# A change to a kernel

A Trainium2 kernel in raw Bass. Each change is traced through the code before it is run; then its result is given, and at the end why.

## The inputs

From the reference program:

~~~python
kernel_name = 'mk_prb_d1_jaxref_r4_e2324d'
_drawn_inputs = setup_inputs
def setup_inputs(seed: int=0):
    np.random.seed(seed)
    _w = jnp.asarray
    def _L0_attn_setup():
        import jax, jax.numpy as jnp
        import numpy as np
        import math
        N_HEADS = 16
        DIM = 256
        B, S = (2, 512)
        def _split_heads(x, n_heads):
            b, s, d = x.shape
            dh = d // n_heads
            return x.reshape(b, s, n_heads, dh).transpose(0, 2, 1, 3)
        key = jax.random.key(seed)
        ks = jax.random.split(key, 9)
        std = 0.02
        inp = {'query': jax.random.normal(ks[0], (B, S, DIM), dtype=jnp.float32), 'mask': jnp.ones((B, S), dtype=jnp.int64), 'q_w': jax.random.normal(ks[1], (DIM, DIM), dtype=jnp.float32) * std, 'q_b': jnp.zeros((DIM,), dtype=jnp.float32), 'k_w': jax.random.normal(ks[2], (DIM, DIM), dtype=jnp.float32) * std, 'k_b': jnp.zeros((DIM,), dtype=jnp.float32), 'v_w': jax.random.normal(ks[3], (DIM, DIM), dtype=jnp.float32) * std, 'v_b': jnp.zeros((DIM,), dtype=jnp.float32), 'out_w': jax.random.normal(ks[4], (DIM, DIM), dtype=jnp.float32) * std, 'out_b': jnp.zeros((DIM,), dtype=jnp.float32)}
        return inp
    _L0_attn_in = _L0_attn_setup()
    def _L0_ffn_setup():
        import jax, jax.numpy as jnp
        import numpy as np
        FP8_MAX = 448.0
        def quant_fp8(x):
            amax = jnp.max(jnp.abs(x)).astype(jnp.float32)
            scale = jnp.minimum(FP8_MAX / jnp.maximum(amax, 1e-12), FP8_MAX)
            x_fp8 = jnp.clip(x * scale, -FP8_MAX, FP8_MAX).astype(jnp.float8_e4m3fn)
            return (x_fp8, 1.0 / scale)
        key = jax.random.key(seed)
        k1, k2, k3 = jax.random.split(key, 3)
        B, S, IN, OUT = (4, 2048, 256, 256)
        input = jax.random.normal(k1, (B, S, IN), dtype=jnp.float32)
        bound = 1.0 / np.sqrt(IN)
        weight = jax.random.uniform(k2, (OUT, IN), dtype=jnp.float32, minval=-bound, maxval=bound)
        bias = jax.random.uniform(k3, (OUT,), dtype=jnp.float32, minval=-bound, maxval=bound)
        return {'input': input, 'weight': weight, 'bias': bias}
    _L0_ffn_in = _L0_ffn_setup()
    _d = {'L0_attn_query': _L0_attn_in['query'], 'L0_attn_mask': _L0_attn_in['mask'], 'L0_attn_q_w': _L0_attn_in['q_w'], 'L0_attn_q_b': _L0_attn_in['q_b'], 'L0_attn_k_w': _L0_attn_in['k_w'], 'L0_attn_k_b': _L0_attn_in['k_b'], 'L0_attn_v_w': _L0_attn_in['v_w'], 'L0_attn_v_b': _L0_attn_in['v_b'], 'L0_attn_out_w': _L0_attn_in['out_w'], 'L0_attn_out_b': _L0_attn_in['out_b'], 'L0_ffn_weight': _L0_ffn_in['weight'], 'L0_ffn_bias': _L0_ffn_in['bias']}
    _x0 = _d['L0_attn_query']
    _d['L0_attn_query'] = jax.random.normal(jax.random.fold_in(jax.random.key(seed), 1), (1, 4096, 256), dtype=_x0.dtype)
    del _x0
    return _d
def setup_inputs(seed=0):
    import zlib
    import numpy as np
    out = dict(_drawn_inputs(seed))
    spreads = {'L0_attn_q_b': (0.0, 0.8),
     'L0_attn_k_b': (0.0, 0.8),
     'L0_attn_v_b': (0.0, 0.316),
     'L0_attn_out_b': (0.0, 0.1)}
    factors = {'L0_attn_q_w': 8.0, 'L0_attn_k_w': 8.0, 'L0_attn_v_w': 8.0}
    for name, (base, spread) in spreads.items():
        noise = np.random.default_rng([zlib.crc32(name.encode()), seed]).standard_normal(out[name].shape)
        drawn = base * np.exp(spread * noise) if base else spread * noise
        out[name] = jnp.asarray(drawn.astype(out[name].dtype))
    for name, factor in factors.items():
        out[name] = (out[name] * factor).astype(out[name].dtype)
    return out
~~~

## The kernel

This version passes the check below. Parts that the changes do not touch are left out, as marked.

~~~python
from contextlib import ExitStack
import concourse.bass as bass
from concourse import mybir
ALU = mybir.AluOpType
ACT = mybir.ActivationFunctionType
AX = mybir.AxisListType
F32 = mybir.dt.float32
BF16 = mybir.dt.bfloat16
F16 = mybir.dt.float16
I32 = mybir.dt.int32
P = 128
HEADS = 16
EPS = 1e-5
FP8_MAX = 448.0
FP8_MIN_NORMAL = 2.0 ** -6
ROUND_TO_3_BITS = 1.5 * 2.0 ** 20
LARGEST_ROUNDED = FP8_MAX + 256.0 * ROUND_TO_3_BITS
EXPONENT_BITS = 0x7F800000
FRACTION = 2.0 ** 23
PARTS = 2
Q_TERMS = (0, 0, 1)
K_TERMS = (0, 1, 0)
TERMS = len(Q_TERMS)
GROUPS = 2
GROUP = 64
OVERFLOW_MARGIN = 2.0 ** 10
HEADROOM = 40.0
ROW_WEIGHT = 2.0 ** 15
TWO_ROW_WEIGHTS = 2.0 ** 113 * (1.0 + 0x7800 / 2.0 ** 23)
HEADROOM_ROW = 5.0
TWO_HEADROOMS = 2.0 ** 11 * (1.0 + 0x4500 / 2.0 ** 23)
Q_LIMIT = 2.0 ** 12
K_LIMIT = 2.0 ** 14
QK_SCALE = 2.0 ** 10
SMALLEST_BOUND = 16.0
LOG2E = 1.4426950408889634
MANTISSA_BITS = 0x007FFFFF
EXP_BIAS = 127.0
EXP_SHIFT = -EXP_BIAS / LOG2E
CURVE_ROOT = -1.00001524 * FRACTION
CURVE_SLOPE = 5.89161538 * FRACTION
CURVE_BASE = 22.8639511 * FRACTION ** 2
CURVE_SCALE = 0.0134250815 * FRACTION ** -3
WIDE = 2
BUFS = 3
RING = 16
VCOLS = 32
def program(nc, x, wq, bq, wk, bk, wv, bv, wo, bo, wf, bf, out):
    _, S, D = x.shape
    DH = D // HEADS
    KD = D // P
    NT = S // P
    CHUNK = 512
    CT = CHUNK // P
    NCH = S // CHUNK
    QB = 4
    UQ = QB * CHUNK
    UNITS = S // UQ
    KT = S // P
    STEPS = UNITS * KT
    UT = UQ // P
    KROWS = TERMS * DH
    STACK = KROWS + PARTS
    UG = UQ // GROUPS
    GT = UG // P
    LOADS = 16 * GROUPS * TERMS
    BLOCKS = P // (PARTS * UT)
    ROW_LOADS = 16 * PARTS * QB
    ALL_ROW_LOADS = 16 * GROUPS * PARTS * BLOCKS
    PAIRS = KT * QB // WIDE
    D_PAIRS = ((KT // 2 - 1, 0), (KT // 2 - 1, 1), (KT - 1, 0), (KT - 1, 1), (KT - 2, 0), (KT - 2, 1))
# ... lines 72 to 78 stand in the diff
    LATE_AT = (33, 63)
    LATE_UNITS = 16
    LATE = LATE_UNITS * len(LATE_AT)
    LATE_COLS = CHUNK // 2
# ... lines 83 to 89 stand in the diff
    AE = PAIRS - D_BLOCKS
    HE, HD = UNITS * AE, UNITS * D_BLOCKS
    SLOTS = RING // WIDE
    SAMPLED = VCOLS
    KEY_TILES = P // VCOLS
    SCALE = float(DH) ** -0.5
    UNIT = LOG2E * FRACTION
    NORM = float(D) ** 0.5
    TO_EXP = SCALE / QK_SCALE
    assert HEADROOM / TO_EXP / ROW_WEIGHT == HEADROOM_ROW
    assert (KD, UNITS, DH, KROWS, RING % WIDE, GROUPS, WIDE) == (2, 2, 16, 48, 0, 2, 2)
    q_dram = nc.dram_tensor("q_parts", [PARTS, HEADS * DH, S], F16, kind="Internal").ap()
    k_dram = nc.dram_tensor("k_parts", [PARTS, HEADS * DH, S], F16, kind="Internal").ap()
    den_dram = nc.dram_tensor("denominators", [KD, UNITS, HEADS // KD, UQ], F32, kind="Internal").ap()
    rden_dram = nc.dram_tensor("reciprocals", [KD, UNITS, HEADS // KD, UQ], F32, kind="Internal").ap()
    xnT_dram = nc.dram_tensor("xnT_copy", [P, KD, S], F32, kind="Internal").ap()
    with ExitStack() as ctx:
        def sb(name, shape, dt=F32):
            return ctx.enter_context(nc.sbuf_tensor(name, shape, dt))
        def sem(name):
            return ctx.enter_context(nc.semaphore(name))
        x_all = sb("x_all", [P, NT, D])
        xn_all = sb("xn_all", [P, NT, D])
        ctxT = xn_all.rearrange("p t d -> p (t d)").rearrange("p (k u t x) -> p k u t x", k=KD, u=UNITS, t=UT)
        ctx_out = [sb(f"ctx_out{i}", [P, CHUNK]) for i in range(UNITS)]
        v_all = sb("v_all", [P, NT, D])
        d_probs = sb("d_probs", [P, QB * CHUNK])
        w_sb = {n: sb(f"w_{n}", [P, KD, D]) for n in "of"}
        for at, n in enumerate("qkv"):
            w_sb[n] = d_probs[:, at * KD * D:(at + 1) * KD * D].rearrange("p (k n) -> p k n", k=KD)
        qk_bias = sb("qk_bias", [P, 2, KD])
        bv_sb = d_probs[:, 3 * KD * D:].rearrange("p (t d) -> p t d", t=2)
        bo_sb = sb("bo_sb", [P, 2, D])
        bf_sb = sb("bf_sb", [P, 2, D])
        ident = sb("ident", [P, P])
        ones = sb("ones", [P, 1])
        table_pad = sb("table_pad", [P, 1])
        stats = sb("stats", [P, 8, 6])
        ln = sb("ln", [P, 6, 8])
        amax = sb("amax", [P, 2, NCH + 1])
        amax_all = sb("amax_all", [P, 2])
        fscale = sb("fscale", [P, 2, 4])
        out_scale = sb("out_scale", [P, 1])
        powers = sb("powers", [P, HALF])
        bits = sb("bits", [P, HALF])
        q_st = sb("q_st", [P, S // GROUPS], F16)
        k_st = sb("k_st", [P, S], F16)
        v_st = sb("v_st", [P, KT, VCOLS])
        probs = sb("probs", [P, RING * CHUNK])
        xnT_words = KD * CHUNK
        xnT = [probs[:, n * xnT_words:(n + 1) * xnT_words].rearrange("p (k c) -> p k c", k=KD) for n in range(NCH)]
        mcol = sb("mcol", [P, UT])
        mpart = sb("mpart", [P, S // CHUNK])
        neg = sb("neg", [P, PARTS, UT], F16)
        neg_full = sb("neg_full", [P, UT])
        neg_row = sb("neg_row", [P, PARTS * UT], F16)
        w_max = sb("w_max", [P, 2 * PARTS])
        w_top = sb("w_top", [2 * PARTS, 1])
        w_diag = sb("w_diag", [2 * PARTS, 2 * PARTS])
        ones_rows = sb("ones_rows", [2 * PARTS, P])
        bounds = sb("bounds", [P, 2])
        part_scale = sb("part_scale", [P, 2])
        k_wanted = sb("k_wanted", [P, 1])
        scale_ok = sb("scale_ok", [P, 1])
        product = sb("product", [P, 1])
        to_exp = sb("to_exp", [P, 1])
        to_bits = sb("to_bits", [P, 1])
        headroom = sb("headroom", [P, 1])
        o_sb = sb("o_sb", [P, CHUNK])
        o_junk = sb("o_junk", [P, CHUNK])
        o_inf = sb("o_inf", [P, UNITS * HEADS])
        o_zero = sb("o_zero", [P, UNITS * HEADS])
        rden = sb("rden", [P, UT])
        all_ok = sb("all_ok", [P, 2])
        flag = sb("flag", [1, 1], I32)
        xq = w_sb["f"][:, :, :].rearrange("p k n -> p (k n)")
# ... lines 166 to 171 left out
        LATE_FROM = 6 * PARTS * CHUNK
        late_parts = [part_words[:, LATE_FROM + i * PARTS * LATE_COLS:LATE_FROM + (i + 1) * PARTS * LATE_COLS]
                      .rearrange("p (a c) -> p a c", a=PARTS) for i in range(LATE_BUFS)]
        late_x = sb("late_x", [P, len(LATE_AT), KD, LATE_COLS])
        late_w = sb("late_w", [P, 2, KD, P])
        rden_rows = late_x.rearrange("p i k c -> p i (k c)")
        dens = late_w.rearrange("p i k c -> p i (k c)")[:, :, 0:P]
        w8T = sb("w8T", [P, KD, D], BF16)
        y_early = [late_w[:, i, 1, :].bitcast(BF16) for i in range(2)]
        y_sb = [t.bitcast(BF16)[:, 0:CHUNK] for t in (powers, bits)]
        o_out = [qt[0], qt[1], powers[:, CHUNK:HALF], bits[:, CHUNK:HALF]]
        banks = ctx.enter_context(nc.psum_tensor("banks", [P, 8, CHUNK], F32))
        misc = banks[:, 7, :]
        x_in = [sem(f"x_in{i}") for i in range(5)]
        q_scaled = sem("q_scaled")
        w_in = {n: sem(f"w_in_{n}") for n in "qkvof"}
        qk_bias_in = sem("qk_bias_in")
        v_bias_in = sem("v_bias_in")
        of_bias_in = sem("of_bias_in")
        fills = sem("fills")
        w_max_ready = sem("w_max_ready")
        w_max_turned = sem("w_max_turned")
        w_top_ready = sem("w_top_ready")
        w_top_shared = sem("w_top_shared")
        scale_chain = sem("scale_chain")
        scale_ready = sem("scale_ready")
        consts = sem("consts")
        ln_chain = sem("ln_chain")
        var_ready = sem("var_ready")
        root_ready = sem("root_ready")
        xn_first = sem("xn_first")
        xn_ready = sem("xn_ready")
        amax_part = sem("amax_part")
        amax_ready = sem("amax_ready")
        amax_shared = sem("amax_shared")
        turned = sem("turned")
        xT_ready = sem("xT_ready")
        xT_saved = [sem(f"xT_saved{i}") for i in range(2)]
        qk_done = sem("qk_done")
        late_w_ready = sem("late_w_ready")
        late_x_in = [sem(f"late_x_in{i}") for i in range(len(LATE_AT))]
        late_hi = sem("late_hi")
        late_ready = sem("late_ready")
        late_saved = [sem(f"late_saved{i}") for i in range(LATE_BUFS)]
        den_in = [sem(f"den_in{i}") for i in range(UNITS)]
        rden_ready = sem("rden_ready")
        rden_saved = sem("rden_saved")
        rden_in = [sem(f"rden_in{i}") for i in range(2)]
        ctx_scaled = sem("ctx_scaled")
        hi_done = sem("hi_done")
        lo_done = sem("lo_done")
        parts_saved = [sem(f"parts_saved{i}") for i in range(4)]
        v_mm = sem("v_mm")
        v_done = sem("v_done")
        flag_ok = sem("flag_ok")
        flag_sum = sem("flag_sum")
        flag_ready = sem("flag_ready")
        pass2_end = sem("pass2_end")
        ctx_saved = [sem(f"ctx_saved{i}") for i in range(UNITS)]
        ffn_done = sem("ffn_done")
        proj_done = sem("proj_done")
        OUT_BUFS = len(o_out)
        y_done = sem("y_done")
        biased = sem("biased")
        added = sem("added")
        x_again = sem("x_again")
        bias_again = sem("bias_again")
        out_ready = sem("out_ready")
        out_saved = [sem(f"out_saved{i}") for i in range(OUT_BUFS)]
        xq_in = sem("xq_in")
        xq_used = sem("xq_used")
        quant_chain = sem("quant_chain")
        GROUPS_OUT = NT // CT
        OUT_ORDER = [g for u in range(UNITS) for g in range(GROUPS_OUT) if g % UNITS == u]
        FLAG_AT = 5
# ... lines 247 to 253 stand in the diff
                return OUT_ORDER[i], i + 1
            return (EARLY // CT, 0) if i == FFN_AT else (None, None)
        def out_terms(again, g):
            return range(KD) if again or g * CT >= EARLY else range(KD - 1, KD)
        SUMS_FROM, BACKLOG, D_DELAY = 6, 2, 11
        class Layout:
            def __init__(self, d_at, max_at=None, late_at=()):
                self.d_at, self.max_at, self.late_at = d_at, max_at, late_at
                order, pairs = [], [(kt, j) for kt in range(KT) for j in range(QB // WIDE) if (kt, j) not in D_PAIRS]
                for p in range(PAIRS + (max_at is not None) + len(late_at)):
                    if p == max_at:
                        order.append(None)
                    elif p in late_at:
                        order.append(late_at.index(p))
                    elif p in d_at:
                        order.append(D_PAIRS[d_at.index(p)])
                    else:
                        order.append(pairs.pop(0))
                self.order = order
                self.places = len(order)
                scored = [(p, pair) for p, pair in enumerate(order) if isinstance(pair, tuple)]
                self.place = {pair: p for p, pair in scored}
                self.a_places = [p for p, pair in scored if pair not in D_PAIRS]
                self.a_index = {p: a for a, p in enumerate(self.a_places)}
                self.takes = [p for p in range(self.places) if p not in self.a_index]
                self.from_half_1 = min(p for p, pair in scored if pair[0] >= KT // 2)
                self.half_0_read = max(p for p, pair in scored if pair[0] < KT // 2)
                self.first_read = max(p for p, pair in scored if pair[0] == 0)
                ready = {kt: max(self.place[kt, j] + (D_DELAY if (kt, j) in D_PAIRS else BUFS)
                                 for j in range(QB // WIDE)) for kt in range(KT)}
                self.sum_rows = sorted(range(KT), key=lambda kt: (ready[kt], kt))
                self.sum_at = {kt: at for at, kt in enumerate(self.sum_rows)}
                self.summed = [1 + max(self.sum_at[kt] for kt in range(half * (KT // 2), (half + 1) * (KT // 2)))
                               for half in range(2)]
                left = list(range(KT))
                self.sums_at = {}
                p = SUMS_FROM
                while left:
                    now = [at for at in left if ready[self.sum_rows[at]] <= p]
                    take = now[0:1] if (p - SUMS_FROM) % 2 == 0 or len(now) > BACKLOG or p > self.places else []
                    self.sums_at[p] = take
                    left = left[len(take):]
                    p += 1
                self.last_sums = p - 1
        class Pass:
            def __init__(self, tag, full):
                self.full = full
                self.q_in = [sem(f"{tag}_q_in{i}") for i in range(2)]
                self.k_first = sem(f"{tag}_k_first")
                self.k_in = [sem(f"{tag}_k_in{i}") for i in range(2)]
                self.row_in = [sem(f"{tag}_row_in{i}") for i in range(2)]
                self.v_in = [sem(f"{tag}_v_in{i}") for i in range(2)]
                self.st_done = sem(f"{tag}_st_done")
                self.exp_done = sem(f"{tag}_exp_done")
                self.pv_done = sem(f"{tag}_pv_done")
                self.acc_free = sem(f"{tag}_acc_free")
                self.misc_full = sem(f"{tag}_misc_full")
                self.misc_free = sem(f"{tag}_misc_free")
                self.row_ready = sem(f"{tag}_row_ready")
                self.max_half = sem(f"{tag}_max_half")
                self.chain = sem(f"{tag}_chain")
                self.d_chain = sem(f"{tag}_d_chain")
                self.d_taken = sem(f"{tag}_d_taken")
                self.d_ready = sem(f"{tag}_d_ready")
                self.ctx_ready = sem(f"{tag}_ctx_ready")
                self.max_links = 3 + UT if full else 3
                self.sum_links = 2 if full else 1
                self.head_links = UNITS * (self.max_links + self.sum_links)
                self.links_0 = 0 if full else self.max_links
                self.max_jobs = UT * (S // CHUNK) if full else 1
# ... lines 324 to 332 stand in the diff
                    self.places_before.append(self.places_before[-1] + lay.places)
                    self.takes_before.append(self.takes_before[-1] + len(lay.takes))
                self.head_places = UNITS * self.layouts[0].places if full else None
                self.head_takes = UNITS * len(self.layouts[0].takes) if full else None
                self.all_takes = HEADS * self.head_takes if full else self.takes_before[-1]
                lays = self.layouts if full else [lay for pair in self.layouts for lay in pair if lay]
                self.summed = [max(lay.summed[half] for lay in lays) for half in range(2)]
            def layout(self, h, u):
# ... lines 341 to 347 stand in the diff
                return self.places_before[h * UNITS + u]
            def take_0(self, h, u):
                if self.full:
                    return h * self.head_takes + (u * len(self.layouts[0].takes) + D_0)
                return D_0 + self.takes_before[h * UNITS + u]
        SAVES, CTX_0, D_0, NORM_LINKS = 16 * QB, 1, 1, 4
        first = Pass("a", False)
        second = Pass("b", True)
        LO_0, SAVED_0, V_0 = 4, 16, 4
        CONSTS, FILLS = 4, 4
        EXP_0 = 2 * HE
        PV_0 = STEPS
        ACC_0 = 1
        def bank_of(o, par):
            return banks[:, 2 + 2 * par + o, :]
        def buffer_of(o, par):
            return 2 * par + o
        FIRST_Q, FIRST_MAX = 5, 6
        LARGEST_AT = ((), (), (), (0,), (1, 2), (3, 4, 5, 6), (7,), ())
        LAST_V_AT = {2: (0, 1), 3: (2,), 4: (3,)}
        def late_item(i):
            if i < LATE // 2:
                o, par, i = i % 2, 0, i // 2
            else:
                o, par, i = 1 - (i - LATE // 2) // (LATE // 4), 1, i % (LATE // 4)
            return o, 2 * (i // 2) + par, i % 2
        def sums_before_reuse(c, h, a):
            if c.full:
                if a < SLOTS:
                    return h * STEPS + PV_0
                u, a = divmod(a - SLOTS, AE)
            else:
                n, a = divmod(h * HE + a - SLOTS, AE)
                if n < 0:
                    return PV_0
                h, u = divmod(n, UNITS)
            lay = c.layout(h, u)
            return h * STEPS + (PV_0 + u * KT + lay.sum_at[lay.order[lay.a_places[a]][0]] + 1)
        SCALES = KD * UNITS * QB
        FIRST_SCALED = HEADS // KD * UNITS + 1
        def scales_loaded(h, u):
            n = h * UNITS + u - FIRST_SCALED
            if h == HEADS - 1:
                return range(SCALES // KD + 2 * u, SCALES // KD + 2 + 6 * u)
            return (n + 1,) if -1 <= n < SCALES // KD - 1 else ()
        def scaled_part(i):
            k, i = divmod(i, SCALES // KD)
            g = OUT_ORDER[i] if k else i
            return k, g % UNITS, g // UNITS
        def heads_scaled(k):
            return HEADS // KD - (k == KD - 1)
        def span(start, count):
            return slice(start, start + count) if isinstance(start, int) else bass.ds(start, count)
        tok = "(t p) d -> p t d"
        x_v = x.rearrange("b s d -> (b s) d").rearrange(tok, p=P)
        out_v = out.rearrange("b s d -> (b s) d").rearrange(tok, p=P)
        block = ctx.enter_context(nc.Block())
        def load_q(eng, c, head, u):
            rows = bass.ds(head * DH, DH)
            for i_term, i in enumerate(Q_TERMS):
                src = q_dram[i, rows, u * UQ:(u + 1) * UQ].rearrange("r (c g x) -> g r c x", g=GROUPS,
                                                                     x=UG // CT)
                for g in range(GROUPS):
                    at = g * GROUP + i_term * DH
                    eng.dma_start(q_st[at:at + DH, u * UG:(u + 1) * UG].rearrange("r (c x) -> r c x", x=UG // CT),
                                 src[g]).then_inc(c.q_in[u], 16)
        def all_rows(k, u):
            heads = (k + 1) * (HEADS // KD)
            return heads * 2 * SAVES - (SAVES if heads == HEADS else 0)
        def save_dens(eng, k, row, u, done):
            for qb in range(QB):
                cols = slice(qb * VCOLS, (qb + 1) * VCOLS)
                to = den_dram[k, u, row:row + 1, :].rearrange("o (t x) -> o t x", x=P)[:, :, cols]
                eng.dma_start(to, ctx_out[u][qb * VCOLS + DH:qb * VCOLS + DH + 1, :].rearrange(
                    "v (t x) -> v t x", x=VCOLS)).then_inc(done, 16)
        def load_dens(eng, k, u):
            count = heads_scaled(k)
            eng.wait_ge(ctx_saved[u], (k * (HEADS // KD) + count) * 2 * SAVES)
            eng.dma_start(dens[0:count * DH, u, :], den_dram[k, u, 0:count].rearrange("h (p c) -> (h p) c", c=P)
                          ).then_inc(den_in[u], 16)
        def save_reciprocals(eng, k, u):
            count = heads_scaled(k)
            eng.wait_ge(rden_ready, k * UNITS + u + 1)
            eng.dma_start(rden_dram[k, u, 0:count].rearrange("h (p c) -> (h p) c", c=P), dens[0:count * DH, u, :]
                          ).then_inc(rden_saved, 16)
        def share_reciprocals(eng, i):
            k, u, part = scaled_part(i)
            eng.wait_ge(rden_saved, 16 * (k + 1) * UNITS)
            if i >= 2:
                eng.wait_ge(ctx_scaled, i - 1)
            src = rden_dram[k, u][:, part * CHUNK:(part + 1) * CHUNK]
            for g in range(heads_scaled(k)):
                eng.dma_start(rden_rows[g * DH:(g + 1) * DH, i % 2, :], src[g, :].partition_broadcast(DH)
                             ).then_inc(rden_in[i % 2], 16)
        def shared_count(i):
            uses = [heads_scaled(scaled_part(j)[0]) for j in range(i % 2, i + 1, 2)]
            return 16 * sum(uses)
        @block.sync
        def _(sp):
            wn = {"q": wq, "k": wk, "v": wv, "o": wo, "f": wf}
            def load_w(n):
                sp.dma_start(w_sb[n][:, :, :], wn[n].rearrange("(k p) n -> p k n", p=P)).then_inc(w_in[n], 16)
            def load_x(t0, t1, s):
                sp.dma_start(x_all[:, t0:t1, :], x_v[:, t0:t1, :]).then_inc(s, 16)
            for t in range(0, CT, 2):
                load_x(t, t + 2, x_in[0])
            load_w("q")
            load_w("k")
            for i, b in enumerate((bq, bk)):
                sp.dma_start(qk_bias[:, i, :], b.rearrange("(k p) -> p k", p=P),
                             allow_slow_non_contiguous=True).then_inc(qk_bias_in, 16)
            def load_chunks(positions, s):
                for m in positions:
                    load_x(CHUNK_AT[m] * CT, (CHUNK_AT[m] + 1) * CT, s)
            load_chunks((1,), x_in[1])
            load_chunks((2, 3), x_in[2])
            for s, n in ((lo_done, LO_0), (v_done, V_0)):
                sp.sem_inc(s, n)
            for i in range(4):
                sp.sem_inc(parts_saved[i], SAVED_0)
            for c in (first, second):
                sp.sem_inc(c.exp_done, EXP_0)
                sp.sem_inc(c.pv_done, PV_0)
                sp.sem_inc(c.acc_free, ACC_0)
                sp.sem_inc(c.d_taken, D_0)
                sp.sem_inc(c.ctx_ready, CTX_0)
            load_w("v")
            for i in range(2):
                sp.dma_start(bv_sb[:, i, :], bv.partition_broadcast(P)).then_inc(v_bias_in, 16)
            load_chunks((4, 5), x_in[3])
            load_chunks((6, 7), x_in[4])
            load_w("f")
            load_w("o")
            for t, b in ((bo_sb, bo), (bf_sb, bf)):
                for i in range(2):
                    sp.dma_start(t[:, i, :], b.partition_broadcast(P)).then_inc(of_bias_in, 16)
            def save_parts(m):
                n = CHUNK_AT[m]
                cols = span(n // 2 * CHUNK + n % 2 * UQ, CHUNK)
                for o in range(2):
                    sp.wait_ge(lo_done, m * 2 + (LO_0 + o + 1))
                    i = buffer_of(o, m % 2)
                    sp.dma_start((q_dram, k_dram)[o][:, 0:P, cols].rearrange("a r c -> r a c"), parts[i][:, :, :]
                                 ).then_inc(parts_saved[i], 16)
            def save_turned(m):
                sp.wait_ge(xT_ready, m * 2 + 2)
                sp.dma_start(xnT_dram[:, :, span(CHUNK_AT[m] * CHUNK, CHUNK)], xnT[m]).then_inc(xT_saved[m // (NCH // 2)], 16)
            def load_k(c, head, piece):
                rows = bass.ds(head * DH, DH)
                cols = (slice(P, S // 2), slice(S // 2, S), slice(0, P))[piece]
                for i_term, i in enumerate(K_TERMS):
                    for g in range(GROUPS):
                        at = g * GROUP + i_term * DH
                        sp.dma_start(k_st[at:at + DH, cols], k_dram[i, rows, cols]
                                     ).then_inc((*c.k_in, c.k_first)[piece], 16)
            def load_rows(c, u, count):
                sp.wait_ge(c.row_ready, count)
                for i in range(PARTS):
                    for g in range(GROUPS):
                        at = g * GROUP + KROWS + i
                        for j in range(QB // GROUPS):
                            r0 = (QB // GROUPS * g + j) * PARTS * UT + i * UT
                            to = q_st[at:at + 1, u * UG + j * CHUNK:u * UG + (j + 1) * CHUNK]
                            sp.dma_start(to.rearrange("o (t x) -> o t x", x=PARTS * UT), neg_row[r0:r0 + UT, :]
                                         ).then_inc(c.row_in[u], 16)
            def load_all_rows(c, u, count):
                sp.wait_ge(c.row_ready, count)
# ... lines 515 to 536 left out
                    load_q(sp, c, 0, u)
            def save_second(n):
                save_parts(n, n // 2, n % 2, 1)
            for m in range(NCH):
                if m < NCH - 1:
                    save_turned(m)
                if m == FIRST_MAX:
                    load_rows(first, 0, 1)
                    save_turned(NCH - 1)
                save_parts(m)
                if m == FIRST_Q - 1:
                    sp.wait_ge(fills, FILLS)
                    for par in range(2):
                        sp.wait_ge(parts_saved[buffer_of(1, par)], SAVED_0 + 16 * (NCH // 4))
                    load_k(first, 0, 2)
                    load_k(first, 0, 0)
            for o in range(2):
                for par in range(2):
                    sp.wait_ge(parts_saved[buffer_of(o, par)], SAVED_0 + 16 * (NCH // 2))
            load_k(first, 0, 1)
            load_q(sp, first, 0, 1)
            for i in range(2):
                sp.wait_ge(xT_saved[i], 16 * NCH // 2)
            def load_late(n):
                for slot in range(len(LATE_AT)):
                    o, chunk, part = late_item(n * len(LATE_AT) + slot)
                    at = chunk * CHUNK + part * LATE_COLS
                    sp.dma_start(late_x[:, slot], xnT_dram[:, :, at:at + LATE_COLS]).then_inc(late_x_in[slot], 16)
            def save_late(n):
                for slot in range(len(LATE_AT)):
                    i = n * len(LATE_AT) + slot
                    o, chunk, part = late_item(i)
                    buf, saved = late_parts[i % LATE_BUFS], late_saved[i % LATE_BUFS]
                    sp.wait_ge(late_ready, i + 1)
                    at = chunk // 2 * CHUNK + chunk % 2 * UQ
                    for a in range(PARTS):
                        rows = (q_dram, k_dram)[o][a, P:2 * P, at:at + CHUNK]
                        if o:
                            sp.dma_start(rows[:, part * LATE_COLS:(part + 1) * LATE_COLS], buf[:, a, :]).then_inc(saved, 16)
                        else:
                            sp.dma_start(rows.rearrange("r (j h x) -> r j h x", j=QB, h=2)[:, :, part, :],
                                         buf[:, a, :].rearrange("r (j x) -> r j x", j=QB)).then_inc(saved, 16)
            def load_quantised(n):
                if n in QUANTISE_BEHIND:
                    i = QUANTISE_BEHIND.index(n)
                    sp.wait_ge(xq_used, i + 1)
                    sp.dma_start(xq, xnT_dram.rearrange("p k s -> p (k s)")[:, i * CHUNK:(i + 1) * CHUNK]).then_inc(xq_in, 16)
            def unit_end(h, u):
                n = h * UNITS + u
                if n < LATE_UNITS:
                    save_late(n)
                    if n + 1 < LATE_UNITS:
                        load_late(n + 1)
                for at, items in ((LATE_UNITS - 4, LATE * 3 // 4), (LATE_UNITS - 1, LATE)):
                    if n == at:
                        for i in range(LATE_BUFS):
                            sp.wait_ge(late_saved[i], 16 * PARTS * items // LATE_BUFS)
            def attend(c):
                if c.full:
                    load_first_head(c)
                else:
                    load_late(0)
                for h in range(HEADS):
                    nxt = h + 1
                    end_0 = c.place_0(h, 0) + c.layout(h, 0).places
                    last = c.layout(h, 1)
                    if c.full:
                        load_all_rows(c, 0, h * 2 + 1)
                        load_all_rows(c, 1, h * 2 + 2)
                    else:
                        if h in (HEADS // KD, HEADS - 1):
                            for u in range(UNITS):
                                load_dens(sp, h // (HEADS - 1), u)
                        load_rows(c, 1, h * 2 + 2)
                        load_quantised(h * UNITS)
# ... lines 612 to 619 stand in the diff
                    if nxt < HEADS:
                        load_q(sp, c, nxt, 0)
                    sp.wait_ge(c.st_done, end_0 + (last.first_read + 1))
                    if nxt < HEADS:
                        load_k(c, nxt, 2)
                    save_context(c, h, 0)
                    if not c.full:
                        if nxt < HEADS:
                            load_rows(c, 0, h * 2 + 3)
                        load_quantised(h * UNITS + 1)
                        for i in scales_loaded(h, 1)[0:2]:
                            share_reciprocals(sp, i)
                    sp.wait_ge(c.st_done, end_0 + (last.half_0_read + 1))
                    if nxt < HEADS:
                        load_k(c, nxt, 0)
                    if not c.full:
                        for i in scales_loaded(h, 1)[2:]:
                            share_reciprocals(sp, i)
                    sp.wait_ge(c.st_done, end_0 + last.places)
                    if not c.full:
                        unit_end(h, 1)
                    if nxt < HEADS:
                        load_k(c, nxt, 1)
                        load_q(sp, c, nxt, 1)
                    save_context(c, h, 1)
                for u in range(2):
                    sp.wait_ge(c.q_in[u], LOADS * HEADS)
                    sp.wait_ge(c.k_in[u], LOADS * HEADS)
                sp.wait_ge(c.k_first, LOADS * HEADS)
                sp.wait_ge(c.row_in[0], (ALL_ROW_LOADS if c.full else ROW_LOADS) * HEADS)
            def outputs(again):
                for i, g in enumerate(OUT_ORDER):
                    n = again * GROUPS_OUT + i
                    for b in range(2):
                        q = (n * 2 + b) % OUT_BUFS
                        sp.wait_ge(out_ready, n * 2 + (b + 1))
                        sp.dma_start(out_v[:, g * CT + 2 * b:g * CT + 2 * b + 2, :],
                                     o_out[q][:, :].rearrange("p (t d) -> p t d", t=2)).then_inc(out_saved[q], 16)
            def outputs_landed(times):
                for q in range(OUT_BUFS):
                    sp.wait_ge(out_saved[q], 16 * times * GROUPS_OUT * 2 // OUT_BUFS)
            attend(first)
            outputs(0)
            sp.wait_ge(flag_ready, 1)
            ok = sp.value_load(flag[0:1, 0:1], min_val=0, max_val=P)
            with sp.If(ok < P):
                outputs_landed(1)
                for t in range(0, NT, 8):
                    load_x(t, t + 8, x_again)
                attend(second)
                sp.wait_ge(pass2_end, 3)
                outputs(1)
                outputs_landed(2)
            outputs_landed(1)
        @block.gpsimd
        def _(pool):
            count = [0]
            def constant(ins):
                count[0] += 1
                ins.then_inc(consts, 1)
                pool.wait_ge(consts, count[0])
            constant(pool.memset(ident[:, :], 0.0))
            constant(pool.affine_select(out=ident[:, :], in_=ident[:, :], compare_op=ALU.not_equal, fill=1.0, base=0,
                                        pattern=[[-1, P]], channel_multiplier=1))
            constant(pool.memset(ones[:, :], 1.0))
            constant(pool.memset(ones_rows[:, :], 1.0))
            def copy_values(c, h, half):
                rows = slice(half * (KT // 2), (half + 1) * (KT // 2))
                src = v_all.rearrange("p (c u i) d -> p u c i d", u=UNITS, i=CT)[:, half]
                pool.tensor_copy(v_st[:, rows, 0:DH].rearrange("p (c i) d -> p c i d", i=CT),
                                 src[:, :, :, bass.ds(h * DH, DH)]).then_inc(c.v_in[half], 1)
            RMAX = bass.bass_isa.ReduceOp.max
            pool.wait_ge(fills, FILLS)
            for half in range(2):
                pool.wait_ge(v_done, V_0 + NCH * (half + 1))
# ... lines 695 to 701 left out
            def add_early(h, u, slot):
                lay, i = first.layout(h, u), (h * UNITS + u - FIRST_EARLY) * len(EARLY_AT) + slot
                pool.wait_ge(first.d_taken, first.take_0(h, u) + lay.takes.index(lay.late_at[slot]) + 1)
                pool.tensor_tensor(x_all[:, i, :], x_all[:, i, :], y_early[i % 2][:, :], ALU.add).then_inc(added, 1)
            def attend(c):
# ... lines 707 to 710 left out
                with pool.Fori(1, FIRST_EARLY // UNITS + 1) as h:
                    head_values(c, h)
                for h in range(FIRST_EARLY // UNITS, HEADS):
                    for u in range(UNITS):
                        for slot in range(len(EARLY_AT)):
# ... lines 716 to 806 left out
        def _(dve):
# ... lines 808 to 973 left out
            def attend(c):
# ... lines 975 to 1028 left out
                def early_part(h, u, slot):
                    lay, i = c.layout(h, u), (h * UNITS + u - FIRST_EARLY) * len(EARLY_AT) + slot
# ... lines 1031 to 1136 left out
                def unit_sampled(h, u, lk):
                    lay, n = c.layout(h, u), h * UNITS + u
                    for p in lay.takes:
                        if p == lay.max_at:
                            sampled_maxima(h, u, lk)
                        elif p in lay.late_at and n < LATE_UNITS:
# ... lines 1143 to 1153 left out
                        if (n, p) in RECIPROCALS_AFTER:
                            reciprocals(*RECIPROCALS_AFTER[n, p])
# ... lines 1156 to 1256 left out
        def _(pe):
# ... lines 1258 to 1299 left out
            def attend(c):
# ... lines 1301 to 1423 left out
                def early_output(h, u, p, slot):
                    i = (h * UNITS + u - FIRST_EARLY) * len(EARLY_AT) + slot
# ... lines 1426 to 1451 left out
                def sampled_heads():
                    for h in range(HEADS):
                        for u in range(UNITS):
                            for p, pair in enumerate(c.layout(h, u).order):
# ... lines 1456 to 1463 left out
                                elif isinstance(pair, int) and h * UNITS + u < LATE_UNITS:
# ... lines 1465 to 1569 left out
~~~

## The check

Each version is built for the chip and then run in the instruction-level simulator with its race detector on. The run must end, and the outputs must be finite and agree with the reference within bounds. A version can fail by a data race, a semaphore race, a deadlock, NaN or inf, wrong values, a read of memory that it has not written, or a refusal by the build. The simulator fills memory that was never written with NaN and refuses most reads of bytes that still belong to an earlier tile.

## Change 1, to the kernel above

~~~diff
--- before.py
+++ after.py
@@ -72,7 +72,7 @@
     D_STEPS = 4
     D_BLOCKS = len(D_PAIRS)
     D_AT = (8, 17, 29, 37, 46, 55)
-    NEXT_D_AT = (8, 17, 29, 37, 45, 53)
+    NEXT_D_AT, NEXT_MAX_AT = (6, 15, 27, 38, 46, 55), 23
     MAX_AT = 25
     LATE_D_AT = ((4, 13, 25, 37, 45, 55), (4, 13, 25, 36, 45, 54))
     LATE_MAX_AT = 21
@@ -83,7 +83,7 @@
     EARLY_AT = LATE_AT
     FIRST_EARLY = 18
     EARLY = (HEADS * UNITS - FIRST_EARLY) * len(EARLY_AT)
-    LAST_D_AT, LAST_EARLY_AT = (7, 16, 25, 37, 46, 55), (34, 63)
+    LAST_D_AT, LAST_EARLY_AT = (7, 16, 25, 38, 46, 55), (35, 63)
     CHUNK_AT = (*range(0, NCH, 2), *range(1, NCH, 2))
     LATE_BUFS = 4
     HALF = 2 * CHUNK
@@ -247,7 +247,7 @@
         FFN_AT = 2
         QUANTISE_BEHIND = (2, 3, *range(4, HEADS * UNITS, UNITS))
         BIAS_BEHIND = {**{n: (n - 5, n - 4) for n in range(5, LATE_UNITS, 2)}, 25: (12,), 27: (13, 14), 29: (15,)}
-        RECIPROCALS_AFTER = {(LATE_UNITS, MAX_AT): (0, 0), (LATE_UNITS, D_AT[3]): (0, 1),
+        RECIPROCALS_AFTER = {(LATE_UNITS, MAX_AT): (0, 0), (LATE_UNITS, D_AT[5]): (0, 1),
                              (HEADS * UNITS - 2, LATE_MAX_AT): (1, 0), (HEADS * UNITS - 2, EARLY_AT[0]): (1, 1)}
         def ffn_group(again, i):
             if again:
@@ -324,9 +324,9 @@
                 self.all_jobs = HEADS * UNITS * self.max_jobs if full else 1
                 self.layouts = [Layout(D_AT)] if full else [
                     [Layout(LATE_D_AT[u], LATE_MAX_AT, LATE_AT) for u in range(UNITS)],
-                    [Layout(D_AT, MAX_AT), Layout(NEXT_D_AT, MAX_AT)],
+                    [Layout(D_AT, MAX_AT)] * UNITS,
                     [Layout(LATE_D_AT[u], LATE_MAX_AT, EARLY_AT) for u in range(UNITS)],
-                    [None, Layout(LAST_D_AT, None, LAST_EARLY_AT)]]
+                    [Layout(NEXT_D_AT, NEXT_MAX_AT, EARLY_AT), Layout(LAST_D_AT, None, LAST_EARLY_AT)]]
                 self.places_before, self.takes_before = [0], [0]
                 for n in range(0 if full else HEADS * UNITS):
                     lay = self.layout(n // UNITS, n % UNITS)
@@ -341,7 +341,8 @@
                 if self.full:
                     return self.layouts[0]
                 n = h * UNITS + u
-                return self.layouts[0 if n < LATE_UNITS else 1 if n < FIRST_EARLY else 2 if n < HEADS * UNITS - 1 else 3][u]
+                return self.layouts[0 if n < LATE_UNITS else 1 if n < FIRST_EARLY else
+                                    3 if n in (FIRST_EARLY, HEADS * UNITS - 1) else 2][u]
             def place_0(self, h, u):
                 if self.full:
                     return h * self.head_places + u * self.layouts[0].places
@@ -612,8 +613,12 @@
                         if h in (HEADS // KD, HEADS - 1):
                             for u in range(UNITS):
                                 save_reciprocals(sp, h // (HEADS - 1), u)
-                        for i in scales_loaded(h, 0):
-                            share_reciprocals(sp, i)
+                                if u == 0:
+                                    for i in scales_loaded(h, 0):
+                                        share_reciprocals(sp, i)
+                        else:
+                            for i in scales_loaded(h, 0):
+                                share_reciprocals(sp, i)
                     sp.wait_ge(c.st_done, end_0)
                     if not c.full:
                         unit_end(h, 0)
~~~

### Trace

1. The diff, hunk by hunk.
 - (a) `NEXT_D_AT` changes value and `NEXT_MAX_AT` = 23 is new. These are schedule places only.
 - (b) `LAST_D_AT` becomes (7, 16, 25, 38, 46, 55) and `LAST_EARLY_AT` becomes (35, 63).
 - (c) `RECIPROCALS_AFTER` moves the (0, 1) reciprocals in unit 16 from `D_AT[3]` to `D_AT[5]`. This touches `dens` and `rden_ready`.
 - (d) `self.layouts`: entry 1 becomes two copies of `Layout(D_AT, MAX_AT)`, and entry 3 gains a layout for u = 0.
 - (e) `layout(h, u)`: units 18 and 31 take entry 3, and units 19 to 30 take entry 2.
 - (f) Sync queue: in heads 8 and 15 the `share_reciprocals` calls move inside the `for u` loop, after the u = 0 save. Other heads keep them in an `else`. This touches `rden_dram`, `rden_rows`, `rden_saved`, `rden_in`.

2. Constants. S = 4096, D = 256, so KD = 2, CHUNK = 512, QB = 4, UQ = 2048, UNITS = 2, KT = 32. PAIRS = 32·4/2 = 64, D_BLOCKS = 6, AE = 58. SCALES = 2·2·4 = 16, and FIRST_SCALED = 16//2·2+1 = 17.

3. Hunks (a), (d), (e): do the layouts build? The new unit 18 layout has 64+1+2 = 67 places. Its special places are 6, 15, 27, 38, 46, 55 for D, 23 for the maximum and 33, 63 for late slots. All are distinct and below 67, so 67−9 = 58 ordinary pairs are popped, exactly 64−6. `self.max_at` = 23 is matched by the None entry. Unit 31 has 66 places with D at 7, 16, 25, 38, 46, 55 and late slots at 35, 63. These are distinct too, and 66−8 = 58.

4. Index check for (e). FIRST_EARLY = 18 gives h = 9, u = 0, so `layouts[3][0]` is the former None, now a Layout. n = 31 gives u = 1 and `layouts[3][1]`. n = 16 and 17 pick entry 1, whose list has length UNITS = 2. The flattening `for lay in pair if lay` still holds objects only. Places and takes before each unit come from the same `self.layout`, so the bases follow. EARLY = (32−18)·2 = 28 is unchanged, and unit 18 still owns two early slots. No index breaks here.

5. Hunk (c): is place 55 ever visited in unit 16? Unit 16 uses `Layout(D_AT, MAX_AT)`, where D_AT[5] = 55 is in `takes`, so `if (n, p) in RECIPROCALS_AFTER` matches at (16, 25) and (16, 55). `reciprocals(0, 0)` comes first and `reciprocals(0, 1)` second, the order that `rden_ready` ≥ k·UNITS+u+1 counts. Its body is left out. On what is printed the two increments of `rden_ready` remain possible, the second only later in unit 16.

6. Hunk (f), head 8, first pass. The queue runs `load_dens(sp, 0, 0)` and `load_dens(sp, 0, 1)`, then load_rows and load_quantised, then the loop. At u = 0: `save_reciprocals(sp, 0, 0)` waits `rden_ready` ≥ 1 and issues one DMA with `.then_inc(rden_saved, 16)`. After it lands, `rden_saved` = 16. Then `if u == 0` runs `for i in scales_loaded(h, 0)`.

7. What does `scales_loaded(8, 0)` return? n = 8·2+0−17 = −1, h is not 15, and −1 ≤ −1 < 16//2−1 = 7, so the result is (0,). The tuple is not empty, so `share_reciprocals(sp, 0)` is traced here.

8. What does that call wait for? `scaled_part(0)`: divmod(0, 8) gives k = 0, i = 0, so g = 0 and the part is (0, 0, 0). The first line is `eng.wait_ge(rden_saved, 16 * (k + 1) * UNITS)` = 16·1·2 = 32. The need is for both units' reciprocals although the part is of u = 0. The line is not in the diff and remains 32.

9. Who can raise `rden_saved` from 16 to 32? The only increment printed is inside `save_reciprocals`, and its only printed call is this loop. The second one, `save_reciprocals(sp, 0, 1)`, is the next trip of the same loop on the same sync queue, after the wait. Could a left-out call from another queue supply it? The earlier version made two calls per k in this loop, which reach 32 for k = 0 and 64 for k = 1, exactly the thresholds. The printed lines leave no place for a third. So the wait at 32 stands in front of the sole instruction that can satisfy it.

10. Does any earlier count help, for instance a preset? `sp.sem_inc` is applied to lo_done, v_done, parts_saved, exp_done, pv_done, acc_free, d_taken and ctx_ready. `rden_saved` is not among them, so it starts at 0. DMA completion counts the full 16 per transfer, as the Trainium skill states for DMA semaphores, so one save yields 16 and no more.

11. Consequences. The sync queue is an instruction stream executed in order at its waits, so everything after stays unissued: `unit_end`, `load_q(sp, c, 9, 0)`, `load_k(c, 9, ...)`, `save_context(c, 8, ...)`, later outputs. Head 9's scores need those loads into `q_st` and `k_st`, so TensorE stops too. No output for any group is stored.

12. Head 15 repeats the shape. `scales_loaded(15, 0)` is range(8, 10); `share_reciprocals(sp, 8)` has k = 1 and wants 64, while 32+16 = 48 is all that could have been reached. It would stop there as well.

13. Can another failure come first? Units 0 to 15 keep their layouts and their sync sequence. Unit 16 has the same places as before, with only a later reciprocal. Unit 17 now uses 46 and 55 in place of 45 and 53, but every index derives from the layout object. The stop is met on the sync queue during units 16 and 17, before unit 18 with its new layout is fed.

14. Weighing. The layout hunks give consistent counts. The moved share is certain on every schedule: a wait for 32 ahead of the second +16 on the same queue. The run is expected to hang in head 8, before any possible ordering fault in the later layouts could matter.

Verdict before the run: it deadlocks (chance of passing: 2 in 100).

### Result

The version deadlocked.

~~~text
DeadlockException: Deadlock detected!
simulate(): machine quiescent with 40 timeline(s) still parked — deadlock:
  core 0 I-11896: parked on SemWait { wait: SyncWait { sync_type: semaphore, id: 148, ant_name: Some("rden_in0"), wait_mode: sem_ge_imm, wait_value: Some(128), wait_reg: None }, receive_overhead_ns: 11 }
  core 0 I-30536: parked on SemWait { wait: SyncWait { sync_type: semaphore, id: 199, ant_name: Some("a_d_taken"), wait_mode: sem_ge_imm, wait_value: Some(154), wait_reg: None }, receive_overhead_ns: 29 }
  core 0 I-46463: parked on SemWait { wait: SyncWait { sync_type: semaphore, id: 191, ant_name: Some("a_pv_done"), wait_mode: sem_ge_reg, wait_value: None, wait_reg: Some("Pool_tmp_2968") }, receive_overhead_ns: 8 }
  core 0 I-6270: parked on SemWait { wait: SyncWait { sync_type
~~~

## Trying a fix

Steps 8 and 9 found it. `rden_in0` at 128 is part 0's full count, 16 · `heads_scaled(0)` = 16 · 8, never sent because `share_reciprocals(sp, 0)` wants `rden_saved` 32 before the second save. Step 12's head 15 needs 48, not 64. The message is cut before any `rden_saved` line.

~~~diff
--- before.py
+++ after.py
@@ -434,5 +434,5 @@
         def share_reciprocals(eng, i):
             k, u, part = scaled_part(i)
-            eng.wait_ge(rden_saved, 16 * (k + 1) * UNITS)
+            eng.wait_ge(rden_saved, 16 * (k * UNITS + u + 1))
             if i >= 2:
                 eng.wait_ge(ctx_scaled, i - 1)
~~~

Part 0 now waits for 16, parts 8 and 9 for 48, each already issued; parts of u = 1 still wait for 32 or 64. Each later save is issued after the wait that counted the earlier ones, so lower waits on parts 2, 4, 6, 10 and 11 stay ordered. `ctx_scaled` asks only for earlier parts' work. The remaining risk is the new layouts of units 17, 18 and 31, whose left-out uses the deadlock hid. Chance of passing: 77 in 100.

The patched version passed the check.

The run confirms that both saves are now reached and the change passes whole; it was not run on a chip. The patch cures the fault, adds no order and gives up nothing. Part 8's wait was mended by the same line. Step 12 is right that the failing code waits there for 64; 48 is the count that covers the bytes that parts 8 and 9 read. That `ctx_scaled` counts only earlier parts' work is likely: the increments stand in left-out lines. The layout hunks and the later reciprocal passed only together, so none is proven alone.

## Why change 1 failed

The deciding rule comes from the code: an increment that stands behind its own wait on one queue never arrives. Before the change both `save_reciprocals` trips were issued ahead of the first share, so a count for both units was safe. A wait that counts the saves up to and including the one of the part's own unit still covers the bytes read. A chip would hang too; not run there.

The trace in hindsight. The forecast was right. Step 9 decided it, and step 12's second stop also recounts. Steps 5 and 9 rested partly on left-out lines: the body of `reciprocals`, and the absence of a third save call. The two runs settle the doubt about outside increments: nothing else released the sync queue in the failing run, and changing that one wait was enough to pass.

To carry over. When a call that waits on a cumulative semaphore count is moved among the instructions that issue its increments on the same queue, for instance between the trips of a loop, recount how many increments have been issued before the wait at its new place.
